# A change to a kernel

A Trainium2 kernel in raw Bass. Each change is traced through the code before it is run; then its result is given, and at the end why.

## The inputs

The reference program's inputs, by name, type and shape:

~~~text
L0_attn_x: float32 [2, 2048, 256]
L0_attn_W1_q: float32 [512, 64]
L0_attn_W2_q: float32 [512, 64]
L0_attn_W1_k: float32 [256, 64]
L0_attn_W2_k: float32 [256, 64]
L0_attn_W_v: float32 [256, 256]
L0_attn_b_v: float32 [256]
L0_attn_W_o: float32 [256, 256]
L0_attn_b_o: float32 [256]
L0_ffn_gate_w: float32 [16, 256]
L0_ffn_gate_b: float32 [16]
L0_ffn_We1: float32 [16, 256, 128]
L0_ffn_be1: float32 [16, 128]
L0_ffn_We2: float32 [16, 128, 256]
L0_ffn_be2: float32 [16, 256]
L0_ffn_We3: float32 [16, 256, 128]
L0_ffn_be3: float32 [16, 128]
L0_ffn_ws1: float32 [256, 256]
L0_ffn_bs1: float32 [256]
L0_ffn_ws2: float32 [256, 256]
L0_ffn_bs2: float32 [256]
L0_ffn_ws3: float32 [256, 256]
L0_ffn_bs3: float32 [256]
~~~

## The kernel

This version passes the check below. Parts that the changes do not touch are left out, as marked.

~~~python
from collections import namedtuple
from contextlib import ExitStack
import concourse.bass as bass
from concourse import mybir
FP32 = mybir.dt.float32
FP16 = mybir.dt.float16
BF16 = mybir.dt.bfloat16
I32 = mybir.dt.int32
ALU = mybir.AluOpType
ACT = mybir.ActivationFunctionType
AX = mybir.AxisListType.X
P = 128
BATCH, T, D = 2, 2048, 256
DC = D // P
TILES = BATCH * T // P
BT = 4
BLOCKS = TILES // BT
BW = BT * P
EPS = 1e-5
E, G, TOPK, INTER = 16, 4, 2, 128
SHARED = 2 * INTER
ROUND = 4
SLOT_TILES = -(-((TOPK * TILES * P + E * (P - 1)) // P) // ROUND) * ROUND
TO_WHOLE = 1.5 * 2.0 ** 23
LOWEST = -3.0e38
H, PL = 16, 6
DH = D // H
HG = 4
GROUPS = H // HG
HR = P // HG
QW = 512
QC = T // QW
KT = T // P
# ... lines 34 to 41 left out
def setup(nc, core, x_dram, ctx):
    sb = lambda name, shape, dt=FP32: ctx.enter_context(nc.sbuf_tensor(name, shape, dt))
    core.x = sb("x_res", [P, TILES, D])
    core.ident = sb("ident", [P, P])
    core.ident16 = sb("ident16", [P, P], FP16)
    core.before = sb("before", [P, P], BF16)
# ... lines 48 to 55 left out
    core.banks = ctx.enter_context(nc.psum_tensor("banks", [P, 8, 512], FP32))
    core.bank = [core.banks[:, i, :] for i in range(8)]
    x_loaded = ring_semaphores(nc, "x_loaded", BLOCKS)
    with nc.Block() as block:
        filled = nc.alloc_semaphore(name="filled")
        @block.sync
        def _(sp):
            rows = dma_rows(x_dram.rearrange("b t d -> (b t) d"))
            for b in range(BLOCKS):
                sp.dma_start(core.x[:, b * BT:(b + 1) * BT, :], rows[:, b * BT:(b + 1) * BT, :]).then_inc(x_loaded[b], 16)
        @block.gpsimd
        def _(pool):
            pool.memset(core.ident[:], 0.0)
            pool.memset(core.ident16[:], 0.0)
            pool.memset(core.before[:], 1.0)
# ... lines 71 to 82 left out
            pool.affine_select(out=core.before[:], in_=core.before[:], compare_op=ALU.is_gt, fill=0.0, base=0,
# ... lines 84 to 87 left out
def norm_statistics(nc, dve, act, core, s, sem, x_loaded=None):
    if dve is not None:
# ... lines 90 to 94 left out
        def block_statistics(i):
            for j in range(BT):
                dve.bn_stats(s.parts[:, bass.ds(i * BT + j, 1), :], core.x[:, bass.ds(i * BT + j, 1), :]
# ... lines 98 to 113 left out
        step(dve.tensor_scalar(s.var[:], s.var[:], 1.0 / D, EPS, ALU.mult, ALU.add))
# ... lines 115 to 128 left out
def block_steps(eng, emit, lag):
    for n in range(4):
        emit(n, n % 2, n // 2)
    with eng.Fori(2, BLOCKS // 2) as i:
        for q in range(2):
            emit(i * 2 + q, q, i)
    for n in range(BLOCKS, BLOCKS + lag):
        emit(n, n % 2, n // 2)
def has_block(n, lag):
    return not isinstance(n, int) or 0 <= n - lag < BLOCKS
def after(n, first):
    return not isinstance(n, int) or n >= first
def ffn(nc, core, w, xn_rows, y_slots, tag, x_loaded=None, out=None):
    ctx = ExitStack()
    with ctx:
# ... lines 144 to 148 left out
        stage = sb("stage", [P, 2, BT, D])
        UP = DC * 2 * INTER + 2
        w_all = sb("w_all", [P, E, UP + 2 * D])
        ws13 = sb("ws13", [P, DC, 2 * SHARED])
        ws2 = sb("ws2", [P, SHARED // P, D])
        bs = sb("bs", [P, 2 * SHARED // P])
        bs2 = sb("bs2", [P, D])
# ... lines 156 to 160 left out
        gate_rows, bs_rows, be_rows = table[15][0:E, 0:D], table[15][0:2 * SHARED // P, D:D + P], table[15][0:2 * E, D + P:D + 2 * P]
        row_hot = region[:, 0:PAIRS * P // 2].bitcast(BF16).rearrange("p (q s) -> p q s", q=PAIRS)
        tile_hot = region[:, PAIRS * P // 2:].bitcast(BF16).rearrange("p (q a s) -> p q a s", q=PAIRS, a=2)
        back = region[:, 0:16 * D].rearrange("p (n d) -> p n d", d=D)
        rows_in = region[:, 16 * D:(16 + ROUND) * D].rearrange("p (n d) -> p n d", d=D)
# ... lines 166 to 168 left out
        def ring(n, width):
            at = taken[0]
            taken[0] += n * width
            return rings[:, at:at + n * width].rearrange("p (n w) -> p n w", n=n)
        w_up, w_down = ring(ROUND, UP), ring(ROUND, 2 * D)
        rows_t, gated, prod_t, y_rows = ring(2, D), ring(2, P), ring(2, P), ring(ROUND, D)
# ... lines 175 to 177 left out
        z_half = sb("z_half", [P, 2, 2 * D])
# ... lines 179 to 190 left out
        sem = semaphores(nc, tag, "half_ready gate_loaded shared_loaded experts_loaded "
                         "stat_step stats var_ready root_ready gate_turned gate_ready staged turned "
                         "xnt0_ready xnt1_ready logits_ready logits_kept logits_turned logits_stored "
                         "route_step shifted exp_ready pairs_ready counted slots_ready hot_ready inverted tokens_ready "
                         "up_ready silu_ready lin_ready prod_ready down_ready z_ready z_added bs2_added "
                         "rows_turned rows_kept up_kept down_kept up_done gated_ready prod_done "
# ... lines 197 to 201 left out
        def tile(buf, t):
            return buf[:, bass.ds(t, 1), :].rearrange("p o d -> p (o d)")
# ... lines 204 to 212 left out
        def runs(n, lag):
            return not isinstance(n, int) or 0 <= n - lag < SLOT_TILES
        @block.sync
        def _(sp):
# ... lines 217 to 222 left out
            sp.dma_start(bs2[:], over_partitions(w["bs2"], P, D)).then_inc(sem.gate_loaded, 16)
# ... lines 224 to 226 left out
            def store_block(n, q, r):
                sp.wait_ge(sem.staged, n + 1)
                sp.dma_start(dma_rows(xn_rows)[:, bass.ds(n * BT, BT), :], stage[:, q, :, :]).then_inc(stage_stored[q], 16)
            block_steps(sp, store_block, 0)
# ... lines 231 to 235 left out
            sp.dma_start(w_all[:, :, UP:UP + D], w["We2"].rearrange("e i d -> i e d")).then_inc(sem.experts_loaded, 16)
            sp.dma_start(w_all[:, :, UP + D:], over_partitions(w["be2"], P, E, D)).then_inc(sem.experts_loaded, 16)
            def store_rows(n, j, r):
                sp.wait_ge(sem.y_ready, n + 1)
                sp.dma_start(y_slots[bass.ds(n * P, P), :], y_rows[:, j, :]).then_inc(row_stored[j], 16)
# ... lines 241 to 243 left out
            if out is not None:
                rows = dma_rows(out.rearrange("b t d -> (b t) d"))
                for g in range(TILES // 8):
                    sp.wait_ge(sem.combined, 8 * (g + 1))
                    sp.dma_start(rows[:, g * 8:(g + 1) * 8, :], x[:, g * 8:(g + 1) * 8, :]).then_inc(sem.out_stored, 16)
# ... lines 249 to 251 left out
        def _(pe):
# ... lines 253 to 258 left out
            def gate_step(n, q, r):
                if has_block(n, 0):
# ... lines 261 to 264 left out
                    for c in range(DC):
                        for j in range(BT):
                            last = pe.transpose(bank[c][:, j * P:(j + 1) * P], stage[:, q, j, c * P:(c + 1) * P], core.ident[:])
                    last.then_inc(sem.turned, 1)
                if has_block(n, 1):
# ... lines 270 to 273 left out
                    for c in range(DC):
                        last = pe.matmul(bank[2][0:E, :], gate_t[:, c, :], xnt[:, c, bass.ds((n - 1) * BW, BW)],
                                         start=(c == 0), stop=(c == DC - 1))
                    last.then_inc(sem.logits_ready, 1)
                if has_block(n, 2):
# ... lines 279 to 281 left out
                    for j in range(BT):
                        last = pe.matmul(bank[3][:, j * E:(j + 1) * E], logits_t[:, j * P:(j + 1) * P], core.ident[0:E, 0:E], start=True, stop=True)
                    last.then_inc(sem.logits_turned, 1)
            block_steps(pe, gate_step, 2)
            def shared_down(i):
                pe.wait_ge(sem.prod_ready, i + 1)
                for j in range(BT):
                    if j % 2 == 0 and after(i, 1):
                        pe.wait_ge(sem.z_ready, 2 * (i - 1) + j // 2 + 1)
                    for c in range(SHARED // P):
                        last = pe.matmul(bank[4 + j // 2][:, j % 2 * D:(j % 2 + 1) * D], s_prod[:, c, j * P:(j + 1) * P],
                                         ws2[:, c, :], start=(c == 0), stop=(c == SHARED // P - 1))
                    if j % 2:
                        last.then_inc(sem.down_ready, 1)
            def shared_up(i):
                for f in range(4):
# ... lines 298 to 302 left out
                    for c in range(DC):
                        last = pe.matmul(bank[f][:, :], ws13[:, c, f * P:(f + 1) * P], xnt[:, c, bass.ds(i * BW, BW)],
                                         start=(c == 0), stop=(c == DC - 1))
                    last.then_inc(sem.up_ready, 1)
            def shared_pairs(first, end):
                with pe.Fori(first, end) as k:
# ... lines 309 to 318 left out
            pe.matmul(bank[6][:, :], core.before[:], assigned[:], start=True, stop=True)
# ... lines 320 to 322 left out
            for q in range(PAIRS):
                last = pe.matmul(bank[7][:, 0:2 * SLOT_TILES], row_hot[:, q, :], tile_hot[:, q, :, :].rearrange("p a s -> p (a s)"),
                                 start=(q == 0), stop=(q == PAIRS - 1))
            last.then_inc(sem.inverted, 1)
# ... lines 327 to 330 left out
            def emit(n, j, r):
                if runs(n, 0):
# ... lines 333 to 335 left out
                    for c in range(DC):
                        last = pe.transpose(bank[j % 2][:, c * P:(c + 1) * P], rows_in[:, j, c * P:(c + 1) * P], core.ident[:])
                    last.then_inc(sem.rows_turned, 1)
                if runs(n, 1):
                    at, m = (j - 1) % ROUND, (j - 1) % 2
# ... lines 341 to 344 left out
                    for f in range(2):
                        for c in range(DC):
                            col_at = (2 * c + f) * INTER
                            last = pe.matmul(bank[2 + m][:, f * P:(f + 1) * P], w_up[:, at, col_at:col_at + INTER],
                                             rows_t[:, m, c * P:(c + 1) * P], start=(c == 0), stop=(c == DC - 1))
                    last.then_inc(sem.up_done, 1)
                if runs(n, 2):
                    at, m = (j - 2) % ROUND, (j - 2) % 2
# ... lines 353 to 356 left out
                    pe.matmul(bank[4 + m][:, 0:D], prod_t[:, m, :], w_down[:, at, 0:D], start=True, stop=True).then_inc(sem.y_done, 1)
            expert_steps(pe, emit, 2)
        @block.scalar
        def _(act):
# ... lines 361 to 365 left out
            def gate_step(n, q, r):
                if has_block(n, 0):
                    act.wait_ge(sem.turned, n + 1)
                    act.activation(xnt[:, 0, bass.ds(n * BW, BW)], bank[0][:, :], ACT.Copy).then_inc(sem.xnt0_ready, 1)
                if has_block(n, 1):
# ... lines 371 to 374 left out
            block_steps(act, gate_step, 1)
# ... lines 376 to 402 left out
            def emit(n, j, r):
                if runs(n, 0):
                    expert = act.value_load(expert_of[0:1, bass.ds(n, 1)], min_val=0, max_val=E - 1)
                    if after(n, ROUND):
                        act.wait_ge(sem.prod_done, n - ROUND + 1)
                    act.activation(w_up[:, j, :], w_all[:, bass.ds(expert, 1), 0:UP].rearrange("p o f -> p (o f)"), ACT.Copy
# ... lines 409 to 412 left out
                    act.activation(rows_t[:, j % 2, :], bank[j % 2][:, 0:D], ACT.Copy).then_inc(sem.rows_kept, 1)
                if runs(n, 1):
                    at, m = (j - 1) % ROUND, (j - 1) % 2
# ... lines 416 to 419 left out
                    act.activation(gated[:, m, :], bank[2 + m][:, 0:P], ACT.Silu, bias=w_up[:, at, UP - 2:UP - 1]).then_inc(sem.gated_ready, 1)
            expert_steps(act, emit, 1)
        @block.gpsimd
        def _(pool):
# ... lines 424 to 426 left out
            with pool.Fori(0, BLOCKS) as i:
                pool.wait_ge(sem.staged, i + 1)
                part = x[:, bass.ds(i * BT, BT), :]
                pool.tensor_tensor(part, part, bs2[:].rearrange("p (o d) -> p o d", o=1).to_broadcast([P, BT, D]), ALU.add
# ... lines 431 to 438 left out
            def shared_out(i):
                for j in range(2):
                    pool.wait_ge(sem.z_ready, 2 * i + j + 1)
                    pair = x[:, bass.ds(i * BT + 2 * j, 2), :].rearrange("p n d -> p (n d)")
                    pool.tensor_tensor(pair, pair, z_half[:, j, :], ALU.add).then_inc(sem.z_added, 1)
# ... lines 444 to 454 left out
            for n in range(SLOT_TILES):
                if n >= ROUND:
                    pool.wait_ge(sem.rows_turned, n - ROUND + 1)
                pool.indirect_dma_start(out=rows_in[:, n % ROUND, :], out_offset=None, in_=xn_rows,
                                        in_offset=bass.IndirectOffsetOnAxis(ap=token_of[:, n:n + 1], axis=0)
# ... lines 460 to 462 left out
            for t in range(TILES):
                if t >= 8:
                    pool.wait_ge(sem.combined, t - 7)
                for k in range(TOPK):
                    pool.indirect_dma_start(out=back[:, 2 * (t % 8) + k, :], out_offset=None, in_=y_slots,
                                            in_offset=bass.IndirectOffsetOnAxis(ap=slots[:, t, k:k + 1], axis=0)
                                            ).then_inc(fetched[t % 8], 16)
        @block.vector
        def _(dve):
            norm_statistics(nc, dve, None, core, s, sem, x_loaded)
            logits = table[0].rearrange("p (t e) -> p t e", e=E)
            def gate_step(n, q, r):
                if has_block(n, 0):
# ... lines 476 to 478 left out
                    for j in range(BT):
                        t = n * BT + j
                        last = dve.tensor_scalar(stage[:, q, j, :], tile(x, t), s.mean[:, bass.ds(t, 1)], s.rstd[:, bass.ds(t, 1)],
                                                 ALU.subtract, ALU.mult)
                    last.then_inc(sem.staged, 1)
                if has_block(n, 1):
                    dve.wait_ge(sem.turned, n)
                    dve.tensor_copy(xnt[:, 1, bass.ds((n - 1) * BW, BW)], bank[1][:, :]).then_inc(sem.xnt1_ready, 1)
                if has_block(n, 3):
                    dve.wait_ge(sem.logits_turned, n - 2)
                    if isinstance(n, int) and n == 3:
                        dve.wait_ge(sem.gate_ready, 1)
                    dve.tensor_copy(logits[:, bass.ds((n - 3) * BT, BT), :].rearrange("p t e -> p (t e)"), bank[3][:, 0:BT * E]
                                    ).then_inc(sem.logits_stored, 1)
            block_steps(dve, gate_step, 3)
# ... lines 494 to 504 left out
            def rows(ap, r):
                return ap.rearrange("p (o m) -> p o m", o=1).to_broadcast([P, r, ap.shape[1]])
            top, total = col[:, 0, :], col[:, 1, :]
            probs, score, work, first, second = table[1], table[2], table[3], table[4], table[5]
# ... lines 509 to 513 left out
            dve.tensor_tensor(by_expert(probs), logits, spread(top, E), ALU.subtract).then_inc(sem.shifted, 1)
            dve.wait_ge(sem.exp_ready, 1)
            step(dve.tensor_reduce(total, by_expert(probs), AX, ALU.add))
            step(dve.reciprocal(total, total))
            step(dve.tensor_tensor(by_expert(probs), by_expert(probs), spread(total, E), ALU.mult))
            step(dve.tensor_tensor(by_expert(score), by_expert(probs), rows(gate_b[:], TILES), ALU.add))
# ... lines 520 to 529 left out
            step(dve.tensor_tensor(by_expert(equal), by_expert(equal), rows(core.lower4[:].rearrange("p g h -> p (g h)"), TILES), ALU.mult))
# ... lines 531 to 536 left out
            for k, pick in ((0, first), (1, second)):
                step(dve.tensor_reduce(top, by_expert(score), AX, ALU.max))
                step(dve.tensor_tensor(by_expert(work), by_expert(score), spread(top, E), ALU.is_equal))
                step(dve.tensor_tensor(by_expert(work), by_expert(work), rows(core.falling[:], TILES), ALU.mult))
                step(dve.tensor_reduce(top, by_expert(work), AX, ALU.max))
                step(dve.tensor_tensor(by_expert(pick), by_expert(work), spread(top, E), ALU.is_equal))
                if k == 0:
                    step(dve.scalar_tensor_tensor(score, first, LOWEST, score, ALU.mult, ALU.add))
            dve.tensor_tensor(assigned[:], first, second, ALU.add).then_inc(sem.pairs_ready, 1)
            for k, pick in ((0, first), (1, second)):
                step(dve.tensor_tensor(work, pick, probs, ALU.mult))
# ... lines 548 to 557 left out
            step(dve.tensor_tensor(expert_major(work), spread(count, TILES), rows(core.full_tiles[:], E), ALU.is_gt))
# ... lines 559 to 564 left out
            for k, pick in ((0, first), (1, second)):
# ... lines 566 to 589 left out
            def emit(n, j, r):
                if runs(n, 0):
                    expert = dve.value_load(expert_of[0:1, bass.ds(n, 1)], min_val=0, max_val=E - 1)
                    if after(n, ROUND):
                        dve.wait_ge(sem.y_ready, n - ROUND + 1)
                    dve.tensor_copy(w_down[:, j, :], w_all[:, bass.ds(expert, 1), UP:].rearrange("p o f -> p (o f)")).then_inc(sem.down_kept, 1)
                if runs(n, 2):
                    at, m = (j - 2) % ROUND, (j - 2) % 2
                    dve.wait_ge(sem.y_done, n - 1)
                    dve.wait_ge(sem.down_kept, n - 1)
                    if after(n, ROUND + 2):
                        dve.wait_ge(row_stored[at], 16 * (r if j >= 2 else r - 1))
                    dve.tensor_tensor(y_rows[:, at, :], bank[4 + m][:, 0:D], w_down[:, at, D:], ALU.add).then_inc(sem.y_ready, 1)
                if runs(n, 1):
                    at, m = (j - 1) % ROUND, (j - 1) % 2
# ... lines 605 to 607 left out
                    dve.scalar_tensor_tensor(prod_t[:, m, :], bank[2 + m][:, P:2 * P], w_up[:, at, UP - 1:UP], gated[:, m, :], ALU.add, ALU.mult
# ... lines 609 to 612 left out
            def combine(t, i):
                xt = tile(x, t)
                dve.wait_ge(fetched[added[0] % 8], 32 * (i + 1))
                dve.scalar_tensor_tensor(xt, back[:, 2 * (added[0] % 8), :], weight[:, 0, bass.ds(t, 1)], xt, ALU.mult, ALU.add
                                         ).then_inc(sem.first_added, 1)
                dve.wait_ge(sem.first_added, t + 1)
                dve.scalar_tensor_tensor(xt, back[:, 2 * (added[0] % 8) + 1, :], weight[:, 1, bass.ds(t, 1)], xt, ALU.mult, ALU.add
# ... lines 620 to 625 left out
def attention(nc, core, w, tag):
    q_dram = nc.dram_tensor(f"{tag}_q", (BLOCKS, GROUPS, P, BW), FP16, kind="Internal").ap()
    k_dram = nc.dram_tensor(f"{tag}_k", (BLOCKS, GROUPS, P, BW), FP16, kind="Internal").ap()
    v_dram = nc.dram_tensor(f"{tag}_v", (BLOCKS, GROUPS, BT, P, P), FP32, kind="Internal").ap()
    lines(nc, core, w, f"{tag}_lines", q_dram, k_dram, v_dram)
    attend(nc, core, w, f"{tag}_attend", q_dram, k_dram, v_dram)
def lines(nc, core, w, tag, q_dram, k_dram, v_dram):
    ctx = ExitStack()
    with ctx:
# ... lines 635 to 639 left out
        w_now = sb("w_now", [P, DC, 2 * D])
        w_prev = sb("w_prev", [P, DC, P])
        w_o, b_o = sb("w_o", [P, DC, D]), sb("b_o", [P, D])
        b_v, b_v_wide = sb("b_v", [P, DC]), sb("b_v_wide", [P, DC, P])
        goes_on = sb("goes_on", [P, BLOCKS])
        stage = sb("stage", [P, 2, BT, D])
# ... lines 646 to 650 left out
        q_out, k_out = sb("q_out", [P, GROUPS, BW], FP16), sb("k_out", [P, GROUPS, BW], FP16)
        v_out = sb("v_out", [P, 2, BT, H, HR])
        sem = semaphores(nc, tag, "weights_loaded stat_step stats var_ready root_ready filled b_wide b_projected b_ready "
                         "staged turned edge_ready xt_ready projected points_ready value_ready other_ready line_step squared "
                         "size_ready feats_ready store_turn q_turned k_turned q_ready k_ready q_stored k_stored bo_added")
# ... lines 656 to 659 left out
        def _(sp):
            heads = [(w["W1_q"], 0), (w["W2_q"], 64), (w["W1_k"], 128), (w["W2_k"], 192), (w["W_v"], 256)]
            for weight, at in heads:
                n = weight.shape[1]
                sp.dma_start(w_now[:, :, at:at + n], weight[0:D, :].rearrange("(c p) n -> p c n", p=P)).then_inc(sem.weights_loaded, 16)
            for weight, at in heads[0:2]:
                sp.dma_start(w_prev[:, :, at:at + 64], weight[D:2 * D, :].rearrange("(c p) n -> p c n", p=P)).then_inc(sem.weights_loaded, 16)
            sp.dma_start(w_o[:], w["W_o"].rearrange("(c p) n -> p c n", p=P)).then_inc(sem.weights_loaded, 16)
            sp.dma_start(b_v[:], w["b_v"].rearrange("(c p) -> p c", p=P), allow_slow_non_contiguous=True).then_inc(sem.weights_loaded, 16)
            sp.dma_start(b_o[:], over_partitions(w["b_o"], P, D)).then_inc(sem.weights_loaded, 16)
            def step(n, q, r):
                if has_block(n, 2):
                    sp.wait_ge(sem.q_ready, 2 * (n - 1))
                    sp.sem_inc(sem.store_turn, 1)
                    sp.dma_start(q_dram[bass.ds(n - 2, 1), :, :, :].rearrange("o g p n -> p (o g) n"), q_out[:]).then_inc(sem.q_stored, 16)
                    sp.wait_ge(sem.k_ready, 2 * (n - 1))
                    sp.sem_inc(sem.store_turn, 1)
                    sp.dma_start(k_dram[bass.ds(n - 2, 1), :, :, :].rearrange("o g p n -> p (o g) n"), k_out[:]).then_inc(sem.k_stored, 16)
                if has_block(n, 0):
                    sp.wait_ge(sem.value_ready, BT * n + BT)
                    for j in range(BT):
                        sp.dma_start(v_dram[bass.ds(n, 1), :, j, :, :].rearrange("o g p n -> p (o g) n"),
                                     v_out[:, q, j, :, :].rearrange("p (g h) r -> p g (h r)", g=GROUPS)).then_inc(v_stored[q], 16)
            block_steps(sp, step, 2)
# ... lines 684 to 688 left out
        def _(pool):
# ... lines 690 to 696 left out
            def step(n, q, r):
                if has_block(n, 0):
                    pool.wait_ge(sem.staged, n + 1)
                    part = x[:, bass.ds(n * BT, BT), :]
                    pool.tensor_tensor(part, part, b_o[:].rearrange("p (o d) -> p o d", o=1).to_broadcast([P, BT, D]), ALU.add
                                       ).then_inc(sem.bo_added, 1)
                if has_block(n, 1):
# ... lines 704 to 712 left out
            block_steps(pool, step, 1)
        @block.tensor
        def _(pe):
            pe.wait_ge(sem.weights_loaded, WEIGHTS)
            pe.wait_ge(sem.b_wide, 1)
            for c in range(DC):
                last = pe.matmul(bank[2][:, 0:D], b_v_wide[:, c, :], w_o[:, c, :], start=(c == 0), stop=(c == DC - 1))
            last.then_inc(sem.b_projected, 1)
            pe.wait_ge(sem.filled, 2)
            pe.wait_ge(sem.b_ready, 1)
            def step(n, q, r):
                if has_block(n, 0):
# ... lines 725 to 727 left out
                    for c in range(DC):
                        for j in range(BT):
                            last = pe.transpose(bank[c][:, j * P:(j + 1) * P], stage[:, q, j, c * P:(c + 1) * P], core.ident[:])
                    last.then_inc(sem.turned, 1)
                if has_block(n, 2):
                    pe.wait_ge(sem.feats_ready, n - 1)
                    for side, first, signal in ((0, 6, sem.q_turned), (1, 4, sem.k_turned)):
                        if side == 0 and after(n, 3):
                            pe.wait_ge(sem.q_ready, 2 * (n - 2))
                        if side == 1:
                            pe.wait_ge(sem.value_ready, BT * (min(n, BLOCKS) if isinstance(n, int) else n))
                            if after(n, 3):
                                pe.wait_ge(sem.k_ready, 2 * (n - 2))
                        for g in range(GROUPS):
                            turned = bank[first + g // 2].bitcast(FP16)
                            for j in range(BT):
                                at = (g % 2) * BW + j * P
                                last = pe.transpose(turned[:, at:at + P],
                                                    feats[:, side, j * H + g * HG:j * H + (g + 1) * HG, :].rearrange("p h r -> p (h r)"),
                                                    core.ident16[:])
                            if g % 2:
                                last.then_inc(signal, 1)
                if has_block(n, 0):
                    pe.wait_ge(sem.xt_ready, 2 * n + 2)
                    for j in range(BT):
                        if after(n, 1):
                            pe.wait_ge(sem.value_ready, BT * (n - 1) + j + 1)
                        if j >= 2 and after(n, 2):
                            pe.wait_ge(sem.k_ready, 2 * (n - 2) + j - 1)
                        now = lambda c: xt[:, c, 1 + j * P:1 + (j + 1) * P]
                        pe.matmul(bank[2 + j], now(0), w_now[:, 0, :], start=True, stop=False)
                        for c in range(DC):
                            pe.matmul(bank[2 + j][:, 0:P], xt[:, c, j * P:(j + 1) * P], w_prev[:, c, :], start=False, stop=False)
                        pe.matmul(bank[2 + j], now(1), w_now[:, 1, :], start=False, stop=True).then_inc(sem.projected, 1)
            block_steps(pe, step, 2)
        @block.scalar
        def _(act):
            norm_statistics(nc, None, act, core, s, sem)
            act.wait_ge(sem.filled, 2)
            def step(n, q, r):
                if has_block(n, 0):
                    act.wait_ge(sem.turned, n + 1)
                    act.activation(xt[:, :, 0:1], xt[:, :, BW:BW + 1], ACT.Copy, scale=goes_on[:, bass.ds(n, 1)]).then_inc(sem.edge_ready, 1)
                    act.wait_ge(sem.edge_ready, n + 1)
                    for c in range(DC):
                        act.activation(xt[:, c, 1:], bank[c], ACT.Copy).then_inc(sem.xt_ready, 1)
                if has_block(n, 2):
                    for buf, first, turned, stored, signal in ((q_out, 6, sem.q_turned, sem.q_stored, sem.q_ready),
                                                               (k_out, 4, sem.k_turned, sem.k_stored, sem.k_ready)):
                        if after(n, 3):
                            act.wait_ge(stored, 16 * (n - 2))
                        for g in range(2):
                            act.wait_ge(turned, 2 * (n - 2) + g + 1)
                            act.activation(buf[:, 2 * g:2 * g + 2, :].rearrange("p g n -> p (g n)"), bank[first + g].bitcast(FP16), ACT.Copy
                                           ).then_inc(signal, 1)
                if has_block(n, 1):
                    act.wait_ge(sem.squared, n)
                    act.activation(size[:], size[:], ACT.Sqrt).then_inc(sem.size_ready, 1)
                if has_block(n, 0):
                    if after(n, 2):
                        act.wait_ge(sem.other_ready, n - 1)
                        act.wait_ge(sem.squared, n - 1)
                        act.wait_ge(v_stored[q], 16 * BT * r)
                    for j in range(BT):
                        act.wait_ge(sem.projected, BT * n + j + 1)
                        act.activation(points[:, q, j:2 * BT:BT, :, :, :].rearrange("p a b h c -> p a (b h c)"),
                                       bank[2 + j][:, 0:2 * P].rearrange("p (a n) -> p a n", a=2), ACT.Copy).then_inc(sem.points_ready, 1)
                        act.activation(v_out[:, q, j, :, 0:DH], bank[2 + j][:, 2 * P:].rearrange("p (h d) -> p h d", h=H), ACT.Copy
                                       ).then_inc(sem.value_ready, 1)
            block_steps(act, step, 2)
        STEPS = 9
        @block.vector
        def _(dve):
            dve.wait_ge(sem.weights_loaded, WEIGHTS)
            dve.tensor_copy(b_v_wide[:], b_v[:].rearrange("p (c o) -> p c o", o=1).to_broadcast([P, DC, P])).then_inc(sem.b_wide, 1)
            norm_statistics(nc, dve, None, core, s, sem)
            dve.wait_ge(sem.b_projected, 1)
            dve.tensor_tensor(b_o[:], bank[2][:, 0:D], b_o[:], ALU.add).then_inc(sem.b_ready, 1)
            dve.wait_ge(sem.filled, 2)
            def step_block(n, q, r):
                if has_block(n, 0):
                    if after(n, 2):
                        dve.wait_ge(sem.turned, n - 1)
                    for j in range(BT):
                        t = n * BT + j
# ... lines 813 to 820 stand in the diff
                    done[0] += 1
                    ins.then_inc(sem.line_step, 1)
                    dve.wait_ge(sem.line_step, (n - 1) * STEPS + done[0])
                dve.wait_ge(sem.points_ready, BT * n)
                if after(n, 2):
                    dve.wait_ge(sem.feats_ready, n - 1)
                p1, p2 = points[:, ring, :, 0, :, :], points[:, ring, :, 1, :, :]
                o = line[:].rearrange("p (a h) c -> p a h c", h=H)
                spread = lambda ap, m: ap.to_broadcast([P, 2 * BT, H, m])
                dve.tensor_tensor(o[:, :, :, 0:3], spread(p1[:, :, :, 0:1], 3), p2[:, :, :, 1:4], ALU.mult)
                dve.tensor_tensor(o[:, :, :, 3:5], spread(p1[:, :, :, 1:2], 2), p2[:, :, :, 2:4], ALU.mult)
                step(dve.tensor_tensor(o[:, :, :, 5:6], p1[:, :, :, 2:3], p2[:, :, :, 3:4], ALU.mult))
                dve.wait_ge(sem.other_ready, n)
                step(dve.tensor_tensor(line[:], line[:], other[:], ALU.subtract))
                step(dve.tensor_tensor(other[:], line[:], line[:], ALU.mult))
                dve.tensor_reduce(size[:], other[:], AX, ALU.add).then_inc(sem.squared, 1)
                dve.wait_ge(sem.size_ready, n)
                step(dve.tensor_scalar(size[:], size[:], 1e-12, None, ALU.max))
                step(dve.reciprocal(inverse[:], size[:]))
                step(dve.tensor_tensor(line[:], line[:], inverse[:].rearrange("p (n o) -> p n o", o=1)
                                       .to_broadcast([P, 2 * BT * H, PL]), ALU.mult))
                lq, lk = line[:, 0:BT * H, :], line[:, BT * H:, :]
                step(dve.tensor_scalar(lk[:, :, 1:5:3], lk[:, :, 1:5:3], -1.0, None, ALU.mult))
                if after(n, 2):
                    dve.wait_ge(sem.k_turned, 2 * (n - 1))
                twice = lambda ap: ap.rearrange("p n (o c) -> p n o c", o=1).to_broadcast([P, BT * H, 2, PL])
                lk = lk[:, :, ::-1]
                q_high = feats[:, 0, :, 0:2 * PL].rearrange("p n (a c) -> p n a c", a=2)
                q_low = feats[:, 0, :, 2 * PL:4 * PL].rearrange("p n (a c) -> p n a c", a=2)
                k_both = feats[:, 1, :, 0:4 * PL].rearrange("p n (a c) -> p n a c", a=2)
                k_high, k_low = k_both[:, :, :, 0:PL], k_both[:, :, :, PL:]
                step(dve.tensor_copy(q_high, twice(lq)))
                step(dve.tensor_copy(k_high, twice(lk)))
# ... lines 854 to 860 stand in the diff
    with ctx:
        sb = lambda name, shape, dt=FP32: ctx.enter_context(nc.sbuf_tensor(f"{tag}_{name}", shape, dt))
        x, banks = core.x, core.banks
        SLOTS, RING, LAG = 3, 4, 2
        ALL = BATCH * GROUPS
        q_now = sb("q_now", [P, HG, T], FP16)
        k_now = sb("k_now", [P, T], FP16)
        v_now = sb("v_now", [P, KT, P])
        probs = sb("probs", [P, RING, HG, QW])
        w_o = sb("w_o", [P, GROUPS, D])
        sums, below = sb("sums", [P, QW]), sb("below", [P, QW])
        heads = sb("heads", [P, 2, QW])
        score = [banks[:, 2 * n:2 * n + 2, :] for n in range(SLOTS)]
        out_bank, proj_bank = banks[:, 6, :], banks[:, 7, :]
        sem = semaphores(nc, tag, "zeroed w_loaded mask_turn shuffle_turn load_turn scores_ready exp_done masked pv_done sums_kept chain_step heads_ready "
                    "proj_done proj_added")
        q_loaded, kv_loaded = ring_semaphores(nc, f"{tag}_q_loaded", QC), ring_semaphores(nc, f"{tag}_kv_loaded", QC)
        block = ctx.enter_context(nc.Block())
        per_chunk = QW // P
        units = [(qc, kt, max(0, kt - per_chunk * qc) * P) for qc in range(QC) for kt in range(per_chunk * (qc + 1))]
# ... lines 881 to 890 stand in the diff
            emit(0)
            with eng.Fori(1, end or ALL) as g:
                emit(g)
        def later(g):
            return not isinstance(g, int) or g > 0
        @block.sync
        def _(sp):
            sp.wait_ge(sem.zeroed, 1)
            for j in range(HG):
                sp.dma_start(w_o[j * HR:j * HR + DH, :, :], w["W_o"].rearrange("(g j d) n -> j d g n", j=HG, d=DH)[j]
                             ).then_inc(sem.w_loaded, 16)
            def load_q(g, m):
                i, gr = batch_of(g) * QC + m, g % GROUPS
                for j in range(HG):
                    rows = slice(j * HR, (j + 1) * HR)
                    sp.dma_start(q_now[rows, j, m * QW:(m + 1) * QW],
                                 q_dram[bass.ds(i, 1), bass.ds(gr, 1), rows, :].rearrange("o g p n -> p (o g n)")).then_inc(q_loaded[m], 16)
            def load_kv(g, m):
                i, gr = batch_of(g) * QC + m, g % GROUPS
                sp.dma_start(k_now[:, m * QW:(m + 1) * QW],
                             k_dram[bass.ds(i, 1), bass.ds(gr, 1), :, :].rearrange("o g p n -> p (o g n)")).then_inc(kv_loaded[m], 16)
                sp.dma_start(v_now[:, m * BT:(m + 1) * BT, :],
                             v_dram[bass.ds(i, 1), bass.ds(gr, 1), :, :, :].rearrange("o g t p n -> p (o g t) n")).then_inc(kv_loaded[m], 16)
            for m in range(QC):
                load_q(0, m)
                load_kv(0, m)
            with sp.Fori(0, ALL - 1) as g:
                for m in range(QC - 1):
                    sp.wait_ge(sem.scores_ready, 2 * (U * g + last_of[m] + 1))
                    sp.sem_inc(sem.load_turn, 1)
                    load_q(g + 1, m)
                for m in range(QC):
                    sp.wait_ge(sem.pv_done, U * g + last_of[QC - 2] + 1 + (m + 1) * BT)
                    sp.sem_inc(sem.load_turn, 1)
                    load_kv(g + 1, m)
                load_q(g + 1, QC - 1)
        @block.tensor
        def _(pe):
            def half_scores(g, u, half):
                qc, kt, c0 = units[u]
                hu = 2 * u + half
                if u == 0 or units[u - 1][0] != qc:
                    if half == 0:
                        pe.wait_ge(q_loaded[qc], 16 * HG * (g + 1))
                        pe.wait_ge(kv_loaded[qc], 32 * (g + 1))
                older = hu - SLOTS if hu >= SLOTS else max(h for h in range(-SLOTS, 0) if (h + 2 * U) % SLOTS == hu % SLOTS)
                if later(g) or older >= 0:
                    pe.wait_ge(sem.exp_done, 2 * U * g + older + 1)
                for j in range(2):
                    h = 2 * half + j
# ... lines 941 to 989 stand in the diff
                for u, (qc, kt, c0) in enumerate(units):
                    for half in range(2):
                        hu = 2 * u + half
                        act.wait_ge(sem.scores_ready, 2 * U * g + hu + 1)
                        if half == 0 and (later(g) or u >= RING):
                            act.wait_ge(sem.pv_done, U * g + u - RING + 1)
                        act.activation(probs[:, u % RING, 2 * half:2 * half + 2, c0:QW], score[hu % SLOTS][:, :, c0:QW], ACT.Exp,
                                       scale=SCALE).then_inc(sem.exp_done, 1)
            groups(act, group)
        @block.gpsimd
        def _(pool):
            pool.memset(q_now[:], 0.0)
            pool.memset(w_o[:], 0.0).then_inc(sem.zeroed, 1)
            def group(g):
                for u in diagonal:
                    c0 = units[u][2]
                    pool.wait_ge(sem.exp_done, 2 * (U * g + u + 1))
                    pool.sem_inc(sem.mask_turn, 1)
                    part = probs[:, u % RING, :, c0:c0 + P]
                    pool.affine_select(out=part, in_=part, compare_op=ALU.is_ge, fill=0.0, base=0,
                                       pattern=[[0, HG], [1, P]], channel_multiplier=-1).then_inc(sem.masked, 1)
            groups(pool, group)
        @block.vector
        def _(dve):
            def chunk(g, qc):
                dve.wait_ge(sem.pv_done, U * g + last_of[qc] + 1)
                if later(g) or qc > 0:
                    dve.wait_ge(sem.heads_ready, QC * g + qc)
                dve.tensor_copy(sums[:], out_bank).then_inc(sem.sums_kept, 1)
                dve.wait_ge(sem.sums_kept, QC * g + qc + 1)
                dve.sem_inc(sem.shuffle_turn, 1)
                dve.stream_shuffle(below[:], sums[:], [DH] * HR).then_inc(sem.chain_step, 1)
                dve.wait_ge(sem.chain_step, 2 * (QC * g + qc) + 1)
                dve.reciprocal(below[:], below[:]).then_inc(sem.chain_step, 1)
                dve.wait_ge(sem.chain_step, 2 * (QC * g + qc) + 2)
# ... lines 1025 to 1034 stand in the diff
                if later(g):
                    add(g, QC - 1)
                add(g, 0)
                for qc in range(1, QC - 1):
                    chunk(g, qc)
                    add(g, qc)
                chunk(g, QC - 1)
            groups(dve, group)
            add(ALL, QC - 1)
    give_back(nc, sem, q_loaded, kv_loaded)
FFN_NAMES = "gate_w gate_b We1 be1 We2 be2 We3 be3 ws1 bs1 ws2 bs2 ws3 bs3"
ATTN_NAMES = "W1_q W2_q W1_k W2_k W_v b_v W_o b_o"
def macaron(nc, d, out):
    w = {n: d[f"L0_ffn_{n}"] for n in FFN_NAMES.split()}
    a = {n: d[f"L0_attn_{n}"] for n in ATTN_NAMES.split()}
    xn_rows = nc.dram_tensor("xn_rows", (BATCH * T, D), FP32, kind="Internal").ap()
    y_slots = nc.dram_tensor("y_slots", (SLOT_TILES * P, D), FP32, kind="Internal").ap()
    core = Core()
    with ExitStack() as ctx:
        x_loaded = setup(nc, core, d["L0_attn_x"], ctx)
        ffn(nc, core, w, xn_rows, y_slots, "f1", x_loaded=x_loaded)
        attention(nc, core, a, "attn")
        ffn(nc, core, w, xn_rows, y_slots, "f2", out=out)
def kernel(**inputs):
    import numpy as np
    import concourse.bacc as bacc
    from concourse.bass_utils import run_bass_kernel_spmd
    nc = bacc.Bacc("TRN2", target_bir_lowering=False, num_devices=1)
    arrays, d = {}, {}
    for name, value in inputs.items():
        a = np.ascontiguousarray(value)
        arrays[name] = a
        d[name] = nc.dram_tensor(name, a.shape, mybir.dt.from_np(a.dtype), kind="ExternalInput").ap()
    out = nc.dram_tensor("out", (BATCH, T, D), FP32, kind="ExternalOutput").ap()
    macaron(nc, d, out)
    return run_bass_kernel_spmd(nc, [arrays], core_ids=[0]).results[0]["out"]
~~~

## The check

Each version is built for the chip and then run in the instruction-level simulator with its race detector on. The run must end, and the outputs must be finite and agree with the reference within bounds. A version can fail by a data race, a semaphore race, a deadlock, NaN or inf, wrong values, a read of memory that it has not written, or a refusal by the build. The simulator fills memory that was never written with NaN and refuses most reads of bytes that still belong to an earlier tile.

## Change 1, to the kernel above

~~~diff
--- before.py
+++ after.py
@@ -813,8 +813,8 @@
                         last = dve.tensor_scalar(stage[:, q, j, :], x[:, bass.ds(t, 1), :].rearrange("p o d -> p (o d)"),
                                                  s.mean[:, bass.ds(t, 1)], s.rstd[:, bass.ds(t, 1)], ALU.subtract, ALU.mult)
                     last.then_inc(sem.staged, 1)
-                if has_block(n, 1):
-                    make_lines(n, 1 - q)
+                if has_block(n, 2):
+                    make_lines(n - 1, q)
             def make_lines(n, ring):
                 done = [0]
                 def step(ins):
@@ -854,7 +854,7 @@
                 dve.tensor_tensor(q_low, twice(lq), q_high, ALU.subtract)
                 dve.tensor_tensor(k_low, twice(lk), k_high, ALU.subtract).then_inc(sem.feats_ready, 1)
                 assert done[0] == STEPS
-            block_steps(dve, step_block, 1)
+            block_steps(dve, step_block, 2)
     give_back(nc, sem, v_stored)
 def attend(nc, core, w, tag, q_dram, k_dram, v_dram):
     ctx = ExitStack()
@@ -881,10 +881,12 @@
         U = len(units)
         last_of = [max(u for u, v in enumerate(units) if v[0] == qc) for qc in range(QC)]
         diagonal = [u for u, (qc, kt, _) in enumerate(units) if kt >= per_chunk * qc]
-        project_at = {10: (3, 0), 11: (3, 1), 12: (0, 0), 13: (0, 1), 21: (1, 0), 22: (1, 1), 33: (2, 0), 34: (2, 1)}
+        project_at = {first + j: (qc, j) for qc, first in ((QC - 1, 7), (0, 11), (1, 19), (2, 31)) for j in range(BT)}
         turn = {3: 0, 0: 1, 1: 2, 2: 3}
-        def projected_before(g, qc, half):
-            return 2 * (QC * g - 1 + turn[qc]) + half
+        def projected_before(g, qc, j):
+            return BT * (QC * g - 1 + turn[qc]) + j
+        def added_before(g, qc, j):
+            return BT // 2 * (QC * g - 1 + turn[qc]) + j // 2
         def batch_of(g):
             return g // GROUPS
         def groups(eng, emit, end=None):
@@ -941,49 +943,51 @@
                     last = pe.matmul(score[hu % SLOTS][:, j, c0:QW], k_now[:, kt * P:(kt + 1) * P],
                                      q_now[:, h, qc * QW + c0:(qc + 1) * QW], start=True, stop=True)
                 last.then_inc(sem.scores_ready, 1)
-            def weigh(g, u):
+            def weigh(g, u, half):
                 qc, kt, c0 = units[u]
-                pe.wait_ge(sem.exp_done, 2 * (U * g + u + 1))
-                if u in diagonal:
-                    pe.wait_ge(sem.masked, len(diagonal) * g + diagonal.index(u) + 1)
-                if kt == 0 and (later(g) or qc > 0):
-                    pe.wait_ge(sem.sums_kept, QC * g + qc)
+                if half == 0:
+                    pe.wait_ge(sem.exp_done, 2 * (U * g + u + 1))
+                    if u in diagonal:
+                        pe.wait_ge(sem.masked, len(diagonal) * g + diagonal.index(u) + 1)
+                    if kt == 0 and (later(g) or qc > 0):
+                        pe.wait_ge(sem.sums_kept, QC * g + qc)
+                middle = (c0 + QW) // 2
+                cols = slice(c0, middle) if half == 0 else slice(middle, QW)
                 for h in range(HG):
                     rows = slice(h * HR, (h + 1) * HR)
-                    last = pe.matmul(out_bank[rows, c0:QW], v_now[:, kt, rows], probs[:, u % RING, h, c0:QW],
-                                     start=(kt == 0), stop=(u == last_of[qc]))
-                last.then_inc(sem.pv_done, 1)
-            def project(g, qc, half):
+                    last = pe.matmul(out_bank[rows, cols], v_now[:, kt, rows], probs[:, u % RING, h, cols],
+                                     start=(kt == 0 and half == 0), stop=(u == last_of[qc] and half == 1))
+                if half == 1:
+                    last.then_inc(sem.pv_done, 1)
+            def project(g, qc, j):
                 mine = g - 1 if qc == QC - 1 else g
                 pe.wait_ge(sem.heads_ready, QC * mine + qc + 1)
-                before = projected_before(g, qc, half)
-                if later(before):
+                before = added_before(g, qc, j)
+                if j % 2 == 0 and (not isinstance(before, int) or before > 0):
                     pe.wait_ge(sem.proj_added, before)
-                for j in range(2):
-                    at = (2 * half + j) * P
-                    last = pe.matmul(proj_bank[:, j * D:(j + 1) * D], heads[:, qc % 2, at:at + P],
-                                     w_o[:, bass.ds(mine % GROUPS, 1), :].rearrange("p o d -> p (o d)"), start=True, stop=True)
-                last.then_inc(sem.proj_done, 1)
+                pe.matmul(proj_bank[:, j % 2 * D:(j % 2 + 1) * D], heads[:, qc % 2, j * P:(j + 1) * P],
+                          w_o[:, bass.ds(mine % GROUPS, 1), :].rearrange("p o d -> p (o d)"), start=True, stop=True).then_inc(sem.proj_done, 1)
             def step(g, u):
-                half_scores(g, u, 0)
-                half_scores(g, u, 1)
-                if u >= LAG:
-                    weigh(g, u - LAG)
-                elif later(g):
-                    weigh(g - 1, U + u - LAG)
+                for half in range(2):
+                    half_scores(g, u, half)
+                    if u >= LAG:
+                        weigh(g, u - LAG, half)
+                    elif later(g):
+                        weigh(g - 1, U + u - LAG, half)
                 if u in project_at:
-                    qc, half = project_at[u]
+                    qc, j = project_at[u]
                     if qc < QC - 1 or later(g):
-                        project(g, qc, half)
+                        project(g, qc, j)
             def group(g):
                 for u in range(U):
                     step(g, u)
             pe.wait_ge(sem.w_loaded, 16 * HG)
             groups(pe, group)
             for u in range(U - LAG, U):
-                weigh(ALL - 1, u)
-            for half in range(2):
-                project(ALL, QC - 1, half)
+                for half in range(2):
+                    weigh(ALL - 1, u, half)
+            for j in range(BT):
+                project(ALL, QC - 1, j)
         @block.scalar
         def _(act):
             def group(g):
@@ -1025,10 +1029,9 @@
                 dve.tensor_tensor(heads[:, qc % 2, :], sums[:], below[:], ALU.mult).then_inc(sem.heads_ready, 1)
             def add(g, qc):
                 mine = g - 1 if qc == QC - 1 else g
-                for half in range(2):
-                    dve.wait_ge(sem.proj_done, projected_before(g, qc, half) + 1)
-                    t = batch_of(mine) * KT + qc * BT + 2 * half
-                    pair = x[:, bass.ds(t, 2), :].rearrange("p n d -> p (n d)")
+                for j in range(0, BT, 2):
+                    dve.wait_ge(sem.proj_done, projected_before(g, qc, j) + 2)
+                    pair = x[:, bass.ds(batch_of(mine) * KT + qc * BT + j, 2), :].rearrange("p n d -> p (n d)")
                     dve.tensor_tensor(pair, proj_bank, pair, ALU.add).then_inc(sem.proj_added, 1)
             def group(g):
                 chunk(g, 0)
~~~

### Trace

1. The diff in order, without judgement.
 - `lines`, vector: `make_lines(n, 1 - q)` under `has_block(n, 1)` becomes `make_lines(n - 1, q)` under `has_block(n, 2)`. The lag goes from 1 to 2. It touches `points`, `line`, `other`, `size`, `feats` and semaphores `squared`, `size_ready`, `feats_ready`, `line_step`.
 - `attend`, tables: `project_at` now lists four steps per chunk. `projected_before` counts by 4, and a new `added_before` counts by 2.
 - `weigh` takes a `half` and splits columns of `out_bank` (bank 6). `start` and `stop` move, and `pv_done` comes with half 1.
 - `project` issues one matmul into half of `proj_bank` (bank 7), with `proj_done` per matmul.
 - `step` interleaves `half_scores` and `weigh` by half, then projects. The tail after the loop follows suit.
 - vector `add`: two pair additions, each waiting for `projected_before(...) + 2`.

2. Does the later `make_lines` still name the right block and ring? BLOCKS = 32 / 4 = 8. At n=2 the call is `make_lines(1, 0)`, block 0 in ring 0. At n=3 it is (2, 1), block 1. In the loop n=4 gives (3, 0), block 2. The tail n=8, 9 gives (7, 0) and (8, 1), blocks 6 and 7. The argument is still block + 1, so `(n - 1) * STEPS + done[0]`, `points_ready` BT*n and `squared` counts are as before, eight calls in all.

3. Can the extra lag close a cycle in `lines`? Scalar step m waits `squared, m`, now met in vector step m+1.
 - That vector step first stages block m+1, waiting `turned, m` (tensor step m-1).
 - It then waits `points_ready, BT*m` (scalar step m-1) and `other_ready, m` (gpsimd, lines left out in part).
 - After the square it waits `size_ready, m`, from scalar step m itself, which is at that point.
 - Then comes `k_turned, 2 * (m - 1)`, from tensor step m. That step needs `feats_ready, m - 1` (vector step m) and `value_ready, BT * m` (scalar step m-1).

 Before its square root, scalar step m waits `q_turned` and `k_turned` for block m-2, which tensor step m also issues after the same `feats_ready, m - 1`. Every edge points to earlier work, so the printed waits close no loop. At the end, scalar step 8 waits `squared, 8`, which vector step 9 gives after `points_ready, 32`.

4. Can `points` or `feats` be overwritten early? Scalar writes ring q for block m after `other_ready, n - 1` and `squared, n - 1`, which cover block m-2. `feats` is rewritten after `k_turned, 2 * (n - 1)`, and tensor issues the q transposes before the k ones. The PSUM page states that matmuls complete in program order, so that wait covers both sides.

5. `attend` numbers: QC = 4, per_chunk = 4. The units are qc0: 0–3, qc1: 4–11, qc2: 12–23, qc3: 24–39, so U = 40 and `last_of` = [3, 11, 23, 39]. `project_at` is (3, j) at 7–10, (0, j) at 11–14, (1, j) at 19–22, (2, j) at 31–34.

6. Are the new counts consistent? For g=0, qc=0, `projected_before` = 4*(0-1+1)+j = 0..3 and `added_before` = 0, 0, 1, 1. For qc=2, 8..11 and 4, 4, 5, 5. For g=1, qc=3: 12..15 and 6, 6, 7, 7, following on. `add` waits 2 then 4 for its two pairs at g=0. Project j=2 rewrites the left half of bank 7 after `proj_added` 1. The pair's two matmuls run with no vector reader between them. These values agree.

7. Does the column split of `weigh` keep accumulation right? At kt=0, c0=0, and half 0 covers 0:256 with `start=True`, half 1 covers 256:512 with `start=False`. The Trainium skill's PSUM page says the first-matmul flag clears the written-bits of the whole 2 KiB bank on the quadrants written, so half 1 finds clear bits and overwrites. Each h writes its own 32-row quadrant. With c0=384 the middle is 448, giving two 64-column pieces. The sums hold; half 1 is last, so `pv_done` comes after both halves.

8. Does the new `project_at` meet the waits of `weigh`? Take g=0. `weigh` runs for unit u-2 at step u, so unit 12 comes at step 14. Unit 12 is qc=2, kt=0, and its half 0 executes `if kt == 0 and (later(g) or qc > 0): pe.wait_ge(sem.sums_kept, QC * g + qc)`, a wait for `sums_kept` >= 2. In `step`, this stands in the `for half` loop, ahead of `if u in project_at`.
 `sums_kept` 2 comes from `dve.tensor_copy(sums[:], out_bank).then_inc(sem.sums_kept, 1)` in `chunk(0, 1)`.

9. What does vector do before `chunk(0, 1)`? Its `group` runs `chunk(g, 0)`, then `if later(g)`, then `add(g, 0)`, then the loop over qc from 1 with `chunk(g, qc)`. For g=0 that is chunk 0, add 0, chunk 1. The second pass of `add(0, 0)`, j=2, waits `projected_before(0, 0, 2) + 2` = 4 on `proj_done`.
 The four increments come from `project(0, 0, j)` at steps 11, 12, 13 and 14. The fourth, j=3, is at step 14, after that step's `weigh(0, 12, ...)`.

10. Trace of the halt. Tensor passes steps 11 and 12 with `proj_done` 2; vector adds the first pair, `proj_added` 1. At step 13, j=2 waits `proj_added` >= 1, which is met, and `proj_done` becomes 3. At step 14 tensor issues `half_scores` half 0, then `weigh(0, 12, 0)`; `exp_done` 26 is reachable, but `sums_kept` stays at 1. Vector sits in `add` waiting for `proj_done` 4. Neither queue can go past its own wait, and no other engine increments either semaphore.
 The old table had `12: (0, 0), 13: (0, 1)`, so the last chunk-0 projection came at step 13, before the wait. The new one ends a step too late.

11. Remaining placements, for the same question. Chunk 3 of g-1 at 7–10: `weigh` of unit 4 at step 6 needs `sums_kept` 4g+1, from `chunk(g, 0)`, which precedes `add(g, 3)`, so it is free. Chunk 1 ends at 22, and unit 24 at step 26 needs chunk 2, which follows add 1; fine. Chunk 2 ends at 34, and unit 0 of g+1 at its step 2 needs chunk 3; fine. Only chunk 0 collides.

12. Weighing. The printed lines of `lines` show no fault, and the counts and the PSUM split hold. The mutual wait at u=14 of group 0 is certain on every schedule, since both sides follow program order with fixed counts. No race was found on the way there and no operand looks illegal. The forecast is that the run stops in `attend`, tensor on `sums_kept` and vector on `proj_done`.

Verdict before the run: it deadlocks (chance of passing: 3 in 100).

### Result

The version deadlocked.

~~~text
DeadlockException: Deadlock detected!
simulate(): machine quiescent with 42 timeline(s) still parked — deadlock:
  core 0 I-4473: parked on SemWait { wait: SyncWait { sync_type: semaphore, id: 114, ant_name: Some("attn_attend_scores_ready"), wait_mode: sem_ge_reg, wait_value: None, wait_reg: Some("SP_tmp_4470") }, receive_overhead_ns: 0 }
  core 0 I-4775: parked on SemWait { wait: SyncWait { sync_type: semaphore, id: 118, ant_name: Some("attn_attend_sums_kept"), wait_mode: sem_ge_imm, wait_value: Some(2), wait_reg: None }, receive_overhead_ns: 29 }
  core 0 I-6383: parked on SemWait { wait: SyncWait { sync_type: semaphore, id: 114, ant_name: Some("attn_attend_scores_ready"), wait_mode: sem_ge_imm, wait_value: Some(30), wait_reg: None }, receive_overhead_ns: 8 }
[cut]
~~~

## Trying a fix

Steps 8 to 10 found it. The wait for `attn_attend_sums_kept` 2 is unit 12's at step 14, ahead of `project(0, 0, 3)`; `scores_ready` 30 is scalar's wait for that step's second half. Vector's `proj_done` wait is cut. Chunk 0 must end at 13, hence chunk 3 at 9.

~~~diff
--- before.py
+++ after.py
@@ -882,5 +882,5 @@
         last_of = [max(u for u, v in enumerate(units) if v[0] == qc) for qc in range(QC)]
         diagonal = [u for u, (qc, kt, _) in enumerate(units) if kt >= per_chunk * qc]
-        project_at = {first + j: (qc, j) for qc, first in ((QC - 1, 7), (0, 11), (1, 19), (2, 31)) for j in range(BT)}
+        project_at = {first + j: (qc, j) for qc, first in ((QC - 1, 6), (0, 10), (1, 19), (2, 31)) for j in range(BT)}
         turn = {3: 0, 0: 1, 1: 2, 2: 3}
         def projected_before(g, qc, j):
~~~

Chunk 0 now projects at steps 10 to 13, so `proj_done` reaches 4 before unit 12 is weighed at step 14. Chunk 3 moves to 6 to 9 because the table holds one entry per step; `chunk(g, 0)` needs only unit 3, weighed at step 5, so `add(g, 3)` can follow in time. Order and counts stay. The remaining risk is a race in `lines` or `attend` that the halt hid; the printed waits show none. Chance of passing: 88 in 100.

The patched version passed the check.

The run confirms that the new placement ends the mutual wait and that no second fault showed; the patched version was not run on a chip. The patch cures the fault: all four-step projections, the column split and the `make_lines` lag stay, and no wait is added. "Chunk 0 must end at 13" is too strict: step 13 is the latest end, since `weigh(0, 12, 0)` comes at step 14. Likewise 9 is the latest end for chunk 3.

## Why change 1 failed

The deciding rule is in the code: each engine's own order plus the fixed counts. In `step`, a projection stands behind that step's `weigh`, and vector adds chunk 0 before it takes chunk 1. Before the change, `13: (0, 1)` put chunk 0's last projection one step ahead of the wait. Engines meet only through semaphores, as the Trainium skill's architecture page says, so a chip would hang too (not run).

The trace in hindsight. Steps 8 to 10 decided it, and they hold when recounted. Step 11 rightly singles out chunk 0 as the only collision. Step 3 rests partly on left-out gpsimd lines for `other_ready`; the patched version, which keeps the `make_lines` lag, shows in the simulator that this part and the column split of step 7 did not fail the check.

To carry over. When producer work is moved later or spread over more steps of an in-order engine, find the last of those steps and check that no wait queued before it depends on a consumer that first needs that work.
